# A change to a kernel

A Trainium2 kernel in raw Bass. Each change is traced through the code before it is run; then its result is given, and at the end why.

## The inputs

The reference program's inputs, by name, type and shape:

~~~text
L0_attn_x: float32 [4, 1024, 128]
L0_attn_wq: float32 [128, 128]
L0_attn_wk: float32 [128, 128]
L0_attn_wv: float32 [128, 128]
L0_attn_wo_w: float32 [128, 128]
L0_attn_wo_b: float32 [128]
L0_ffn_gate_w: float32 [128, 8]
L0_ffn_gate_b: float32 [8]
L0_ffn_w1: float32 [8, 128, 512]
L0_ffn_b1: float32 [8, 512]
L0_ffn_w2: float32 [8, 512, 128]
L0_ffn_b2: float32 [8, 128]
L1_attn_Wq: float32 [128, 128]
L1_attn_Wk: float32 [128, 128]
L1_attn_Wv: float32 [128, 128]
L1_attn_Wo: float32 [128, 128]
L1_ffn_w_gate: float32 [352, 128]
L1_ffn_w_up: float32 [352, 128]
L1_ffn_w_down: float32 [128, 352]
~~~

## The kernel

This version passes the check below. Parts that the changes do not touch are left out, as marked.

~~~python
import math
import struct
from contextlib import ExitStack
import concourse.bass as bass
from concourse import mybir
P = 128
HALF = 512
TH = HALF // P
DK = 8
G = 4
NG = 4
T = 8
NH = 2
E, FC = 8, 4
BLK = 16
NB = 4
PHASES = [(0, 0), (0, 1), (1, 0), (0, 2), (1, 1), (0, 3), (1, 2), (1, 3)]
PHASE_OF = {lb: p for p, lb in enumerate(PHASES)}
STEPS = [[(g, qh, kt) for qh in range(NH) for g in range(NG) for kt in range(T)],
         [(g, qh, kt) for qh in range(NH) for g in range(NG) for kt in range(TH * (qh + 1))]]
QUADS = [[(g, qt, kh) for qh in range(NH) for g in range(NG) for qt in range(TH * qh, TH * qh + TH)
          for kh in range(NH if layer == 0 else 1 + qh)] for layer in range(2)]
NT = 2 * T + E - 1
RING = 7
AHEAD = 12
LEAD = 26
W_STEPS, W_FIRST, X_STEPS = 12, 7, 4
POOL_STEPS = 8
class Plan:
    def __init__(self):
        self.slots = []
        self.start = []
        self.place = {}
        at = LEAD + AHEAD
        for layer, b in PHASES:
            self.start.append(at)
            at += len(STEPS[layer])
        self.end = at
        for p, (layer, b) in enumerate(PHASES):
            i = self.start[p]
            for s in STEPS[layer]:
                self.slot(i)["step"] = (p,) + s
                self.slot(i + 1)["pv"] = (p,) + s
                g, qh, kt = s
                if g % 2 and kt == self.kts(p, qh) - 1:
                    self.slot(i + 1)["out"] = (p, g // 2, qh)
                    self.force(i + 2, ("fin", p, g // 2, qh))
                i += 1
            i = self.start[p] - AHEAD
            for q in QUADS[layer]:
                self.slot(i)["quad"] = (p,) + q
                g, qt, kh = q
                if qt % TH == TH - 1 and kh == (NH - 1 if layer == 0 else qt // TH):
                    self.slot(i)["combine"] = (p, g, qt // TH)
                    self.force(i + 1, ("mtr", p, g, qt // TH))
                    self.slot(i + 2)["sp"].append(("rows", p, g, qt // TH))
                i += 1
        self.prepare(0, 0)
        self.weights(12)
        for b in range(2):
            self.slot(LEAD + AHEAD - 2 + 24 * b)["sp"].append(("zero", b))
        for p, (layer, b) in enumerate(PHASES):
            if layer == 0:
                self.finish(p)
                if p:
                    self.tiles(p)
            else:
                self.finish(p)
            if p + 1 < len(PHASES):
                if PHASES[p + 1][0] == 0:
                    self.prepare(p + 1, self.start[p] + 2 if p else self.gated[p] + 2 * T + 2)
                    if p == 0:
                        self.tiles(p)
                else:
                    lead = max(self.start[p], self.done[PHASE_OF[0, PHASES[p + 1][1]]]) + 1
                    self.prepare(p + 1, lead)
        self.number()
    def kts(self, p, qh):
        return T if PHASES[p][0] == 0 else TH * (qh + 1)
    def slot(self, i):
        while len(self.slots) <= i:
            self.slots.append(dict(step=None, pv=None, out=None, quad=None, combine=None, xs=[], act=[],
                                   late=[], pool=[], sp=[], small=[[] for _ in range(4)]))
        return self.slots[i]
    def force(self, i, event):
        self.slot(i)["xs"].append(event)
        return i
    def put(self, i, event, most=0):
        if not most:
            for k in range(3):
                if not self.slot(i + k)["xs"]:
                    return self.force(i + k, event)
            most = 2
        while len(self.slot(i)["xs"]) >= most:
            i += 1
        return self.force(i, event)
    def chain(self, key, i, steps, every=1):
        place = max(self.place.get(key, 0), 4 * i)
        at = []
        for e in steps:
            self.slot(place // 4)["small"][place % 4].append(e)
            at.append(place // 4)
            place += every
        self.place[key] = place
        return at
    done = {}
    def finish(self, p):
        layer, b = PHASES[p]
        for h in range(NH):
            i = self.start[p] + len([s for s in STEPS[layer] if s[1] <= h]) + 2
            if layer == 0:
                self.put(i - 12, ("cT", p, h))
            i = self.put(i, ("of", p, h))
            i = self.put(i + 1, ("fp", p, h))
        self.done[p] = max(self.done.get(p, 0), i + 1)
        if layer == 1:
            self.done[p] = max(self.done[p], self.ffn_done[p] + 1)
            self.slot(self.done[p])["sp"].append(("put", b))
        return i
    ffn_done = {}
    moved = 0
    def tiles(self, p):
        layer, b = PHASES[p]
        i = self.gated[p]
        for c in range(2 * T):
            self.slot(i + 1 + c)["pool"].append(("scatter", p, c))
        first = max(i + 3 + 2 * T, self.moved + 1)
        for n in range(2):
            self.slot(max(i + 1 + 2 * T, self.moved + 1))["sp"].append(("wt", p, n))
            self.slot(max(i + 2 + 2 * T, self.moved + 1))["sp"].append(("xs", p, n))
        to = {0: self.start[1] - 10, 1: self.start[3] - 4, 2: self.start[5] - 4, 3: self.start[6] - 8}[b]
        j = self.put(first, ("y", p, -1))
        self.slot(j + 1)["sp"].append(("xs", p, 2))
        for n in range(NT):
            i = max(j + 1, first + n * (to - first) // NT)
            j = self.put(i, ("unit", p, n), 0 if p else 2)
            j = self.put(j + 1, ("y", p, n), 0 if p else 2)
            self.slot(j + 1)["sp"].append(("ys", p, n))
            if n + 2 < NT:
                self.slot(j + 1)["sp"].append(("wt", p, n + 2))
            if n + 3 < NT:
                self.slot(j + 1)["sp"].append(("xs", p, n + 3))
        self.moved = j + 1
        i = j + 2
        for k in range(2):
            for t in range(T):
                i = max(i, j + 2)
                self.slot(i + t // 2)["pool"].append(("gather", p, k, t))
            i = self.chain("comb", i + T // 2 + 1, [("comb", p, k, h) for h in range(NH)], 2)[-1] + 1
        self.done[p] = max(self.done.get(p, 0), i + 1)
    gated = {}
    def weights(self, i):
        self.chain("w", i, [("wq", k) for k in range(W_FIRST)])
        self.place["w"] = 4 * self.start[0] + 8
        at = self.chain("w", 0, [("wq", k) for k in range(W_FIRST, W_STEPS)], 2)[-1]
        for m in range(3):
            at = self.put(at + 1, ("wT", m))
        self.slot(at + 1)["sp"].append(("ones",))
    def prepare(self, p, at):
        layer, b = PHASES[p]
        if layer == 0 and b:
            self.slot(max(0, at - 3))["sp"].append(("x", b))
        i = self.chain("ln", at, [("stats", p, t) for t in range(0, T, 2)]
                       + [("means", p, t) for t in range(0, T, TH)] + [("var", p)])[-1]
        self.slot(i)["pool"].append(("rstd", p))
        i = self.chain("ln", i + 1, [("norm", p, t) for t in range(0, T, 2)])[-1]
        for h in range(NH):
            i = self.put(i + 1, ("xT", p, h), 3)
        first = i
        for q in (1, 0):
            for h in range(NH):
                if layer == 0:
                    i = self.put(i + 1, ("pj", p, q, h, "a"), 3)
                    i = self.put(i, ("pj", p, q, h, "b"), 3)
                    if p:
                        self.slot(i)["pool"].append(("sum", p, q, h))
                        self.slot(i + 1)["pool"].append(("rem", p, q, h))
                    else:
                        self.slot(i + 1)["small"][3].append(("rem", p, q, h))
                    self.slot(i + 1)["act"].append(("hi", p, q, h))
                    self.slot(i + 1)["late"].append(("mid", p, q, h))
                else:
                    i = self.put(i + 1, ("pj", p, q, h, ""), 3)
                    self.slot(i + 1)["act"].append(("mid", p, q, h))
                self.slot(i + 2)["pool"].append(("lo", p, q, h))
                if q == 0 or h:
                    self.slot(i + (3 if p or q or not h else 10))["sp"].append(("store", p, q, h))
        for h in range(NH):
            for g in range(NG):
                self.slot(i + (6, 8 if p else 11)[h] + g)["sp"].append(("load", p, h, g))
        if layer == 0:
            j = self.put(i + 1 if p else self.start[0] + 2, ("lg", p))
        for h in range(NH):
            i = self.put(i + 1, ("v", p, h))
        if layer == 0:
            j = self.chain("gate", j + 1, [("best", p, t) for t in range(0, T, 2)]
                           + [("which", p, t) for t in range(0, T, 2)] + [("diff", p)])[-1]
            self.slot(j)["late"].append(("gates", p))
            j = self.chain("gate", j + 1, [(k, p) for k in ("soft0", "soft1", "soft2", "hits", "scan", "weigh", "cw")])[-1]
            j = self.put(j + 1, ("rt", p))
            j = self.chain("gate", j + 1, [(k, p) for k in ("need", "round", "ends", "starts", "place", "own",
                                                            "posf", "pos", "past", "upto", "whose")])[-1]
            self.gated[p] = max(i, j)
        else:
            for h in range(NH):
                j = self.chain("fp4", first + 1, [("xq", p, h, k) for k in range(X_STEPS)])[-1]
                i = max(i, self.rounding(j + 1, ("xq", p, h)))
                i = self.put(i + 1, ("xqT", p, h))
            for t in range(T):
                i = self.put(i + 1, ("gu", p, t, 0))
                i = self.put(i, ("gu", p, t, 1))
                j = self.chain("fp4", i + 1, [("hq", p, t, k) for k in range(X_STEPS)])[-1]
                k = self.rounding(j + 1, ("hq", p, t))
                k = self.put(k + 1, ("turn", p, t))
                self.place["pool"] = max(self.place["pool"], k)
                self.ffn_done[p] = self.put(k + 1, ("down", p, t))
                i = max(i, j + 1)
    def rounding(self, i, what):
        i = max(i, self.place.get("pool", 0))
        self.slot(i)["late"].append(("abs",) + what)
        for k in range(0, POOL_STEPS, 2):
            i += 1
            self.slot(i)["pool"].append(("round",) + what + (k,))
        self.place["pool"] = i
        self.place["fp4"] = 4 * (i + 1)
        return i
    def number(self):
        self.steps, self.quads, self.outs, self.mtrs, self.combines, self.masks = {}, {}, {}, {}, {}, {}
        self.xs, self.by, self.fins, self.ring = {}, {}, {}, []
        self.parts, self.parts0, self.pools = {}, {}, {}
        self.at = {"E": {}, "M": {}, "X": {}}
        taken = {"A": 0, "D": 0}
        mid = 0
        for s in self.slots:
            if s["step"] is not None:
                self.steps[s["step"]] = len(self.steps)
                p, g, qh, kt = s["step"]
                if PHASES[p][0] == 1 and kt // TH == qh:
                    self.masks[s["step"]] = len(self.masks)
            if s["quad"] is not None:
                self.quads[s["quad"]] = len(self.quads)
            if s["out"] is not None:
                self.outs[s["out"]] = len(self.outs)
            if s["combine"] is not None:
                self.combines[s["combine"]] = len(self.combines)
            for j in range(4):
                for kind, key, n in (("E", s["step"], self.steps), ("M", s["quad"], self.quads)):
                    if key is not None:
                        k = 4 * n[key] + j
                        self.at[kind][k] = len(self.ring)
                        self.ring.append((kind, k))
            for e in s["xs"]:
                who = "D" if e[0] in ("pj", "lg", "rt", "mtr", "fin", "gu", "down", "fp") else "A"
                k = len(self.xs)
                self.xs[e] = k
                self.by[e] = (who, taken[who])
                taken[who] += 1
                self.at["X"][k] = len(self.ring)
                self.ring.append(("X", e))
                if e[0] == "fin":
                    self.fins[e[1:]] = len(self.fins)
                if e[0] == "mtr":
                    self.mtrs[e[1:]] = len(self.mtrs)
                if e[0] == "pj" and e[4] != "a":
                    self.parts[e[1:4]] = len(self.parts)
                    if e[4] == "b":
                        self.parts0[e[1:4]] = len(self.parts0)
            s["pool"].sort(key=lambda e: e[0] in ("scatter", "gather"))
            for e in s["pool"]:
                if e[0] == "round" and e[-1] == POOL_STEPS - 2:
                    self.pools[e[1:-1]] = len(self.pools)
    def bank(self, kind, k):
        return self.at[kind][k] % RING
PLAN = Plan()
def two_layer_block(nc, x, wqa0, wqb0, wka0, wkb0, wv0, wo0, gate_w, gate_b, w1, b1, w2, b2wo,
                    wq1, wk1, wv1, wo1, wg, wu, wd, rope_c, rope_s, ident_d, diag_d, expert_d, out,
                    scratch):
    f32, bf16, u32 = mybir.dt.float32, mybir.dt.bfloat16, mybir.dt.uint32
    ALU, ACT, X = mybir.AluOpType, mybir.ActivationFunctionType, mybir.AxisListType.X
    plan = PLAN
    B, S, D = x.shape
    H = NG * G
    F = w1.shape[2]
    F1 = wg.shape[0]
    FC1 = -(-F1 // P)
    FL = F1 - (FC1 - 1) * P
    SCALE = 1.0 / math.sqrt(DK)
    EPS = 1e-5
    VC = DK + 1
    VW = 3 * VC
    OW = 32
    MROW = 6 * DK
    ROWS = MROW + 2
    NEG = -1e30
    ONES = struct.unpack("f", struct.pack("I", 0x3F803F80))[0]
    NX = 3
    SPLIT, SHIFT = 2.0 ** 22 + 1.0, 1.5 * 2.0 ** 22
    WHOLE = 1.5 * 2.0 ** 23
    ctx = ExitStack()
    with ctx:
        def sb(name, shape, dt=f32):
            return ctx.enter_context(nc.sbuf_tensor(name, shape, dt))
        def ps(name, width):
            return ctx.enter_context(nc.psum_tensor(name, [P, width], f32))
        def sem(name):
            return ctx.enter_context(nc.semaphore(name))
        names = ["wqa0", "wqb0", "wka0", "wkb0", "wv0", "wo0", "wq1", "wk1", "wv1", "wo1"]
        W = {n: sb("s_" + n, [P, D]) for n in names}
# ... lines 309 to 335 left out
        stats = sb("stats", [P, T, 6])
        mv = sb("mv", [P, T, 2])
        var = sb("var", [P, T])
# ... lines 339 to 343 left out
        QX = [sb(f"QX{i}", [P, NH, H // 2, HALF], bf16) for i in range(2)]
        KX = [sb(f"KX{i}", [P, H // 2, S], bf16) for i in range(2)]
        VX = [sb(f"VX{i}", [P, T, H // 2 * VW]) for i in range(2)]
        PR = sb("PR", [P, 2, G * HALF])
# ... lines 348 to 367 left out
        before = sb("before", [P, E * 2 * T + E])
# ... lines 369 to 371 left out
        posf = sb("posf", [P, 2 * T])
        at = [sb(f"at{i}", [P, 2 * T], u32) for i in range(2)]
        past = sb("past", [P, NT, E])
        upto = sb("upto", [P, NT])
        whose = [sb(f"whose{i}", [P, NT], u32) for i in range(2)]
        cw = [sb(f"cw{i}", [P, T, E + 1]) for i in range(2)]
        cT = sb("cT", [E + 1, HALF])
# ... lines 379 to 382 left out
        hq = sb("hq", [P, F1])
        NBK = (2 * FC1 * D + F1) // BLK
# ... lines 385 to 387 left out
        xqT = sb("xqT", [P, S])
# ... lines 389 to 415 left out
        def keys(t, h, lo, hi, rows):
            r = 64 * (h % 2)
            return t[r:r + rows, h // 2, lo:hi]
        def queries(t, h, lo, hi, rows):
            r = 64 * (h % 2)
            return t[r:r + rows, lo // HALF, h // 2, lo % HALF:(hi - 1) % HALF + 1]
        xs = [nc.dram_tensor(f"rows_in{i}", (NT * P, D), f32, kind="Internal").ap() for i in range(2)]
        ys = [nc.dram_tensor(f"rows_out{i}", (NT * P, D), f32, kind="Internal").ap() for i in range(2)]
# ... lines 424 to 427 left out
        PARTS = ((0, 0, 1, 1, 0, 2), (0, 1, 0, 1, 2, 0))
# ... lines 429 to 434 left out
]
# ... lines 436 to 444 left out
        def tile(p, n):
            return NT * PHASES[p][1] + n
        def tile_before(N, k):
            return PHASE_OF[0, (N - k) // NT], (N - k) % NT
        def values(p, h, kt):
            g, j = h // G, h % G
            at_ = VW * (G * (g // 2) + j) + VC * (g % 2)
            return VX[p % 2][:, kt, at_:at_ + 2 * VC]
        def mm(dst, lhsT, rhs, start=True, stop=True, **kw):
            return nc.tensor.matmul(dst, lhsT, rhs, start=start, stop=stop, **kw)
        def turn(dst, src):
            return nc.tensor.transpose(dst, src, ident[0:src.shape[0], 0:src.shape[0]])
        def copy(dst, src):
            return nc.scalar.activation(dst, src, ACT.Copy)
        def flat(t, i):
            return t[:, TH * i:TH * i + TH, :].rearrange("p t d -> p (t d)")
        def blocks(t):
            return t.rearrange("p (n k) -> p n k", k=BLK)
        def wide(t, n):
            return t[:, 0:n // BLK].rearrange("p (n o) -> p n o", o=1).to_broadcast([P, n // BLK, BLK])
        def bank(e):
            return ring[plan.bank("X", plan.xs[e])]
        def filled(e):
            return plan.xs[e] + 1
        def freed(e):
            who, k = plan.by[e]
            return s_freed[who], k + 1
        def turned(N):
            return yx[(N + 1) % 2][:, D:D + P]
        def sums(n):
            return hid[n % 2][:, :] if n in (2, 3) else ra[:, n % 2, :]
        def left(n):
            return oT[n % 2][:, :] if n in (2, 3) else rb[:, n % 2, :]
        def quantized(w):
            if w[0] == "xq":
                return flat(xn[1], w[2]), flat(xn[1], w[2]), HALF
            return hs[:, :], hq[:, :], F1
        with nc.Block() as block:
            @block.sync
            def _(sp):
# ... lines 485 to 494 left out
                for dst, src in loads_d:
                    sp.dma_start(dst, src).then_inc(s_wD, 16)
                sp.wait_ge(s_wD, 16 * len(loads_d))
                for s in plan.slots:
                    for e in s["sp"]:
# ... lines 500 to 507 left out
                        if e[0] == "ones":
                            sp.wait_ge(s_x, filled(("wT", 2)))
                            for o in range(2):
                                r = 64 * o + MROW
# ... lines 512 to 522 left out
                        if e[0] == "load":
                            _, p, qh, g = e
                            if g == 0:
# ... lines 526 to 531 left out
                                if p >= 2:
                                    sp.wait_ge(s_e, 4 * (plan.steps[(p - 2,) + STEPS[PHASES[p - 2][0]][-1]] + 1))
                            hs_ = slice(G // 2 * g, G // 2 * g + G // 2)
                            for o in range(2):
# ... lines 536 to 542 left out
                        if e[0] == "rows":
                            _, p, g, qh = e
                            sp.wait_ge(*freed(("mtr", p, g, qh)))
                            for o in range(2):
                                for a in range(2):
# ... lines 548 to 552 left out
                        if e[0] == "wt":
# ... lines 554 to 557 left out
                            if N >= 2:
                                sp.wait_ge(*freed(("unit",) + tile_before(N, 2)))
                                sp.wait_ge(s_x, filled(("y",) + tile_before(N, 2)))
                            ex = sp.value_load(whose[b % 2][0:1, n:n + 1], min_val=0, max_val=E - 1)
# ... lines 562 to 567 left out
                        if e[0] == "xs":
# ... lines 569 to 571 left out
                            if N >= 2:
                                P_, n_ = tile_before(N, 2)
                                sp.wait_ge(s_x, filled(("y", P_, n_ - 1)))
                            sp.dma_start(xg[N % 2][:, :], xs[b % 2][P * n:P * n + P, :]).then_inc(s_xg[N % 2], 16)
                        if e[0] == "ys":
                            _, p, n = e
# ... lines 578 to 583 left out
                        if e[0] == "put":
                            b = e[1]
                            p = PHASE_OF[1, b]
                            sp.wait_ge(*freed(max([("fp", p, NH - 1), ("down", p, T - 1)], key=plan.xs.get)))
                            sp.dma_start(out_v[b], xr[b % NX][:, :, :]).then_inc(s_out[b], 16)
                for b in range(B):
                    sp.wait_ge(s_out[b], 16)
                for q in range(3):
                    sp.wait_ge(s_scr[q], 96 * len(PHASES))
                for g in range(NG):
                    sp.wait_ge(s_op[g], 64 * len(PHASES))
                    sp.wait_ge(s_oq[g], 32 * len(PHASES))
                sp.wait_ge(s_row, 64 * len(plan.mtrs))
                for i in range(2):
                    sp.wait_ge(s_ys[i], 16 * (NT * B // 2))
                    sp.wait_ge(s_wt[i], 48 * (NT * B // 2))
            @block.gpsimd
            def _(pool):
# ... lines 602 to 604 left out
                for i in range(2):
                    nc.gpsimd.memset(cw[i][:, :, :], 1.0).then_inc(s_pre, 1)
                nc.gpsimd.memset(KX[0][:, :, :].rearrange("p h n -> p (h n)").bitcast(f32), ONES).then_inc(s_pre, 1)
                def clear(i):
                    v3 = VX[i][:, :, :].rearrange("p t (n w) -> p (t n) w", w=VW)
                    nc.gpsimd.memset(v3[:, :, DK:VW:2 * VC], 1.0).then_inc(s_pre, 1)
                    nc.gpsimd.memset(v3[:, :, VC:2 * VC], 0.0).then_inc(s_pre, 1)
# ... lines 612 to 619 left out
                rounds = lows = 0
                def pace(s, late=False):
                    if s["pv"] is not None and not late:
                        pool.wait_ge(s_pv, plan.steps[s["pv"]] + 1)
                    elif s["quad"] is not None:
                        pool.wait_ge(s_mr, 4 * (plan.quads[s["quad"]] + 1))
                for s in plan.slots:
                    for e in s["pool"]:
                        if e[0] == "rstd":
                            p = e[1]
                            pool.wait_ge(s_var, p + 1)
                            nc.gpsimd.tensor_tensor(rstd[:, :], var[:, :], minus_half[:, :], ALU.pow).then_inc(s_rstd, 1)
                        if e[0] in ("sum", "rem", "lo"):
                            _, p, q, h = e
                            n = plan.parts[p, q, h]
                            half = slice(HALF * h, HALF * h + HALF)
                        if e[0] == "sum":
                            pool.wait_ge(*freed(("pj", p, q, h, "b")))
                            nc.gpsimd.tensor_tensor(sums(n), sums(n), left(n),
                                                    ALU.add).then_inc(s_sum, 1)
# ... lines 640 to 678 left out
                        if e[0] == "round":
# ... lines 680 to 683 left out
                            for k in (k0, k0 + 1):
# ... lines 685 to 687 left out
                                if k == 1:
                                    pool.wait_ge(s_pl, rounds)
                                    if w[0] == "hq" and w[2]:
                                        pool.wait_ge(s_x, filled(("turn", w[1], w[2] - 1)))
                                    ins = nc.gpsimd.tensor_scalar(dst, b_, SPLIT, None, ALU.mult)
                                if k in (2, 3):
# ... lines 694 to 711 left out
            def _(act):
                act.wait_ge(s_set, 1)
                copy(warm[:, :], minus_half[:, 0:1])
                def exps(s, js):
# ... lines 716 to 720 left out
                    if n >= 2:
                        act.wait_ge(s_pv, n - 1)
                    for j in js:
                        k = 4 * n + j
                        act.wait_ge(s_e, k + 1)
                        nc.scalar.activation(PR[:, n % 2, HALF * j + off:HALF * j + HALF],
                                             ring[plan.bank("E", k)][:, off:HALF], ACT.Exp,
                                             scale=SCALE).then_inc(s_ex, 1)
                for i, s in enumerate(plan.slots):
# ... lines 730 to 742 left out
                    for e in s["act"]:
# ... lines 744 to 746 left out
                        if e[0] == "hi":
                            if p:
                                act.wait_ge(s_scr[2 if q else h], 96 * p)
                            act.wait_ge(s_sum, plan.parts0[p, q, h] + 1)
                            copy(parts[:, q, 0, half], sums(n)).then_inc(s_hi, 1)
                        else:
                            act.wait_ge(*freed(("pj", p, q, h, "")))
                            copy(parts[:, q, 1, half], left(n)).then_inc(s_mid, 1)
                    exps(s, (2, 3))
                    for e in s["xs"]:
                        if plan.by[e][0] == "A" or (e[0] == "gu" and e[3] == 0) or (e[0] == "pj" and e[4] == ""):
                            act.wait_ge(s_x, filled(e))
                        src = bank(e)
                        if e[0] == "xT":
# ... lines 761 to 763 left out
                        if e[0] == "pj" and e[4] == "":
                            _, p, q, h, _ = e
                            if p:
                                act.wait_ge(s_scr[2 if q else h], 96 * p)
                            copy(parts[:, q, 0, HALF * h:HALF * h + HALF], src[:, :]).then_inc(s_hi, 1)
                        if e[0] == "v":
                            _, p, h = e
                            if p < 2:
                                act.wait_ge(s_pre, (6, 8)[p])
                            if p >= 2:
                                act.wait_ge(s_pv, plan.steps[(p - 2,) + STEPS[PHASES[p - 2][0]][-1]] + 1)
                            dst = VX[p % 2][:, TH * h:TH * h + TH, :].rearrange("p t (m j w) -> p (t m) j w", j=G, w=VW)
                            v4 = src[:, :].rearrange("p (u g j w) -> p u g j w", g=2, j=G, w=DK)
                            copy(dst[:, :, :, 0:DK], v4[:, :, 0])
                            copy(dst[:, :, :, 2 * VC:2 * VC + DK], v4[:, :, 1]).then_inc(s_freed["A"], 1)
                        if e[0] == "cT":
                            copy(cT[:, :], src[0:E + 1, :]).then_inc(s_freed["A"], 1)
                        if e[0] == "y":
                            N, n = tile(*e[1:]), e[2]
                            if N >= 2 and n >= 0:
                                act.wait_ge(s_ys[N % 2], 16 * (N // 2))
                            c = slice(D if n < 0 else 0, D if n == NT - 1 else D + P)
                            copy(yx[N % 2][:, c], src[:, c]).then_inc(s_freed["A"], 1)
                        if e[0] == "unit":
                            N = tile(*e[1:])
                            if N == 0:
                                act.wait_ge(s_rem, 4)
                            if N >= 2:
                                act.wait_ge(s_x, filled(("y",) + tile_before(N, 2)))
                            for fc in range(FC):
                                ins = nc.scalar.activation(hid[N % 2][:, P * fc:P * fc + P], src[:, P * fc:P * fc + P],
                                                           ACT.Relu, bias=b1r[N % 2][:, fc:fc + 1])
                            ins.then_inc(s_freed["A"], 1)
                        if e[0] == "xqT":
                            copy(xqT[:, HALF * e[2]:HALF * e[2] + HALF], src[:, :]).then_inc(s_freed["A"], 1)
                        if e[0] == "gu":
                            _, p, t, up = e
# ... lines 801 to 803 left out
                            if t or b:
                                was = (p, t - 1) if t else (PHASE_OF[1, b - 1], T - 1)
                                act.wait_ge(*freed(("gu",) + was + (0,)))
                            nc.scalar.activation(th[:, :], src[:, 0:F1], ACT.Tanh, scale=0.5).then_inc(s_th, 1)
                        if e[0] == "turn":
# ... lines 809 to 818 left out
                    for e in s["late"]:
                        if e[0] == "mid":
                            _, p, q, h = e
                            n = plan.parts[p, q, h]
                            act.wait_ge(s_rem, plan.parts0[p, q, h] + 1)
                            copy(parts[:, q, 1, HALF * h:HALF * h + HALF], left(n)).then_inc(s_mid, 1)
                        if e[0] == "gates":
                            act.wait_ge(s_dv, PHASES[e[1]][1] + 1)
                            nc.scalar.activation(ev[:, :], dv[:, :], ACT.Exp).then_inc(s_ev, 1)
                        if e[0] == "abs":
                            n = plan.pools[e[1:]]
                            width = quantized(e[1:])[2]
                            act.wait_ge(s_yq, n + 1)
                            nc.scalar.activation(bq[:, 0:width], yq[:, 0:width], ACT.Abs).then_inc(s_ab, 1)
            @block.tensor
            def _(pe):
                pe.wait_ge(s_wA, 16 * len(loads_a))
                def vacant(kind, k):
                    r = plan.at[kind][k] - RING
                    if r >= 0:
                        was, of = plan.ring[r]
                        if was == "E":
                            pe.wait_ge(s_ex, of + 1)
                        if was == "M":
                            pe.wait_ge(s_mr, of + 1)
                        if was == "X":
                            pe.wait_ge(*freed(of))
                def products(s, pair):
                    step, quad = s["step"], s["quad"]
# ... lines 848 to 881 left out
                for s in plan.slots:
# ... lines 883 to 904 left out
                    for e in s["xs"]:
# ... lines 906 to 912 left out
                        if e[0] == "pj":
                            _, p, q, h, part = e
                            layer, b = PHASES[p]
                            pe.wait_ge(*freed(("xT", p, h)))
                            if layer:
                                pe.wait_ge(s_wD, 16 * len(loads_d))
                            src = flip
                            ins = mm(dst[:, :], W["w" + "qk"[q] + part + str(layer)][:, :],
                                     src[:, HALF * h:HALF * h + HALF])
                        if e[0] == "lg":
                            p = e[1]
                            pe.wait_ge(s_wB, 16 * len(loads_b))
                            pe.wait_ge(*freed(("xT", p, NH - 1)))
                            for t in range(T):
                                ins = mm(dst[:, E * t:E * t + E], flip[:, P * t:P * t + P], gw[:, :])
                        if e[0] == "v":
                            _, p, h = e
                            layer, b = PHASES[p]
                            pe.wait_ge(s_wB, 16 * len(loads_b))
                            src = flip
                            for t in range(TH):
# ... lines 934 to 950 left out
                        if e[0] == "unit":
                            N = tile(*e[1:])
# ... lines 953 to 956 left out
                        if e[0] == "y":
# ... lines 958 to 961 left out
                            if n >= 0:
                                pe.wait_ge(*freed(("unit",) + e[1:]))
                                for fc in range(FC):
                                    ins = mm(dst[:, 0:D], hid[N % 2][:, P * fc:P * fc + P],
# ... lines 966 to 976 left out
                        if e[0] == "of":
                            _, p, h = e
                            pe.wait_ge(*freed(("fin", p, NG // 2 - 1, h)))
                            for t in range(TH):
                                ins = turn(dst[:, P * t:P * t + P], otok[:, t, :])
                        if e[0] == "fp":
                            _, p, h = e
                            layer = PHASES[p][0]
                            pe.wait_ge(*freed(("of", p, h)))
                            if layer == 0:
                                pe.wait_ge(s_wC, 16 * len(loads_c))
                                pe.wait_ge(*freed(("cT", p, h)))
                            for t in range(TH):
                                ins = mm(dst[:, P * t:P * t + P], ofT[:, P * t:P * t + P], W["wo" + str(layer)][:, :],
# ... lines 991 to 993 left out
                        if e[0] == "xqT":
                            _, p, h = e
                            pe.wait_ge(s_rd, plan.pools["xq", p, h] + 1)
                            for t in range(TH):
                                ins = turn(dst[:, P * t:P * t + P], xn[1][:, TH * h + t, :])
                        if e[0] == "gu":
                            _, p, t, up = e
                            pe.wait_ge(*freed(("xqT", p, NH - 1)))
                            ins = mm(dst[:, 0:F1], xqT[:, P * t:P * t + P], (wgT, wuT)[up][:, :])
                        if e[0] == "turn":
                            _, p, t = e
                            pe.wait_ge(s_rd, plan.pools["hq", p, t] + 1)
                            for c in range(FC1):
                                w = min(P, F1 - P * c)
                                ins = turn(dst[0:w, P * c:P * c + P], hq[:, P * c:P * c + w])
                        if e[0] == "down":
                            _, p, t = e
                            pe.wait_ge(*freed(("turn", p, t)))
                            for c in range(FC1):
                                w = min(P, F1 - P * c)
# ... lines 1014 to 1026 left out
            def _(dve):
# ... lines 1028 to 1030 left out
                def own():
                    if counted:
                        dve.wait_ge(s_dve, counted)
                def count(ins):
                    nonlocal counted
                    counted += 1
                    ins.then_inc(s_dve, 1)
                def link(ins):
                    count(ins)
                    own()
# ... lines 1041 to 1086 left out
                ROUTING = ("soft0", "soft1", "soft2", "hits", "scan", "need", "round", "ends", "starts", "place", "own",
                           "posf", "pos", "past", "upto", "whose", "weigh", "cw")
                def small_step(e):
# ... lines 1090 to 1104 left out
                    if kind == "var":
                        own()
                        v.tensor_scalar(var[:, :], mv[:, :, 1], EPS, None, ALU.add).then_inc(s_var, 1)
                    if kind == "norm":
                        dve.wait_ge(s_rstd, p + 1)
                        if e[2] == 0 and b:
                            was = PHASE_OF[layer, b - 1]
                            dve.wait_ge(s_x, filled((("xT", "xqT")[layer], was, NH - 1)))
                            if layer == 0:
                                dve.wait_ge(s_sc[b - 1], 16 * 2 * T)
# ... lines 1115 to 1139 left out
                    if kind == "hits":
# ... lines 1141 to 1144 left out
                        if b:
                            dve.wait_ge(s_x, filled(("rt", PHASE_OF[0, b - 1])))
                        own()
                        for i in range(2):
# ... lines 1149 to 1197 left out
                    if kind == "whose":
                        own()
                        if b >= 2:
                            last = tile(PHASE_OF[0, b - 2], NT - 1)
                            for N in (last - 1, last):
                                dve.wait_ge(s_wt[N % 2], 48 * (N // 2 + 1))
                        v.tensor_scalar(whose[b % 2][:, :], upto[:, :], E - 1.0, None, ALU.min).then_inc(s_pos, 1)
                    if kind == "weigh":
                        own()
                        count(v.tensor_tensor(
                            past[:, :, :].rearrange("p n e -> p (n e)")[:, 0:P].rearrange("p (e c) -> p e c", e=E), hit[:, :].rearrange("p (e c) -> p e c", e=E),
                            pr[b % 2][:, :, :].rearrange("p i t -> p (i t)").rearrange("p (o c) -> p o c", o=1
                                                                                   ).to_broadcast([P, E, 2 * T]),
                            ALU.mult))
                    if kind == "cw":
                        own()
                        if b >= 2:
                            dve.wait_ge(s_x, filled(("cT", PHASE_OF[0, b - 2], NH - 1)))
                        w4 = past[:, :, :].rearrange("p n e -> p (n e)")[:, 0:P].rearrange("p (e i t) -> p i t e", e=E, i=2)
                        v.tensor_tensor(cw[b % 2][:, :, 0:E], w4[:, 0], w4[:, 1], ALU.add).then_inc(s_cw, 1)
                    if kind == "comb":
                        _, p, i, h = e
                        b = PHASES[p][1]
                        if h == 0:
                            dve.wait_ge(s_yg[i], 16 * T * (b + 1))
                            dve.wait_ge(s_xn, T * (p + 1))
                        own()
                        for t in range(TH * h, TH * h + TH):
                            ins = v.scalar_tensor_tensor(xr[b % NX][:, t, :], yg[:, D * t:D * t + D], pr[b % 2][:, i, t:t + 1],
                                                         xr[b % NX][:, t, :], ALU.mult, ALU.add)
                            if t == T - 1:
                                ins.then_inc(s_comb, 1)
                                dve.wait_ge(s_comb, 2 * b + i + 1)
                            else:
                                count(ins)
                    if kind == "rem":
                        _, p, q, h = e
                        n = plan.parts[p, q, h]
                        dve.wait_ge(s_hi, n + 1)
                        v.tensor_tensor(left(n), sums(n), parts[:, q, 0, HALF * h:HALF * h + HALF],
                                        ALU.subtract).then_inc(s_rem, 1)
                    if kind == "wq":
                        own()
                        if e[1] == 0:
                            dve.wait_ge(s_raw, 16 * len(loads_raw))
                        ins = weight_step(e[1])
                        if e[1] == W_STEPS - 1:
                            ins.then_inc(s_wq, 1)
                        else:
                            count(ins)
                    if kind in ("xq", "hq"):
                        w, k = e[:-1], e[-1]
                        n = plan.pools[w]
                        src, _, width = quantized(w)
                        nb = width // BLK
# ... lines 1253 to 1266 left out
                        if k == 3:
                            if kind == "xq":
                                dve.wait_ge(s_x, filled(("xT",) + w[1:]))
                            v.scalar_tensor_tensor(blocks(yq[:, 0:width]), blocks(src), 1.0 - 2.0 ** -22,
                                                   wide(ri, width), ALU.mult, ALU.mult).then_inc(s_yq, 1)
                for s in plan.slots:
# ... lines 1273 to 1286 left out
                    for e in s["xs"]:
# ... lines 1288 to 1316 left out
                        if e[0] == "fin":
# ... lines 1318 to 1320 left out
                            if g == 0 and (p or qh):
                                dve.wait_ge(s_x, filled(("of", p if qh else p - 1, 1 - qh)))
                            for i in range(2):
                                dst = otok[:, :, G * DK * (2 * g + i):G * DK * (2 * g + i) + G * DK]
# ... lines 1325 to 1327 left out
                        if e[0] == "gu":
# ... lines 1329 to 1331 left out
                            else:
                                dve.wait_ge(s_th, T * PHASES[p][1] + t + 1)
                                dve.wait_ge(s_yq, plan.pools["hq", p, t])
                                ins = v.scalar_tensor_tensor(hs[:, :], th[:, :], 1.0, src[:, 0:F1], ALU.add, ALU.mult)
                        if e[0] in ("down", "fp"):
# ... lines 1337 to 1342 left out
                            ins = v.tensor_tensor(dst, dst, src[:, 0:D] if e[0] == "down" else src[:, :], ALU.add)
# ... lines 1344 to 1351 left out
def kernel(**inputs):
# ... lines 1353 to 1356 left out
    D, S, E = 128, 1024, 8
    turned = lambda w: np.ascontiguousarray(w.T)
    twice = lambda w, i: turned(np.concatenate([w[i::2], w[i::2]], axis=0))
    pos = np.arange(S, dtype=np.float32)[:, None]
# ... lines 1361 to 1386 left out
    for name, v in arrays.items():
        v = arrays[name] = np.ascontiguousarray(v)
        args.append(nc.dram_tensor("in_" + name, v.shape, mybir.dt.from_np(v.dtype), kind="ExternalInput").ap())
    out = nc.dram_tensor("out_0", a["L0_attn_x"].shape, mybir.dt.float32, kind="ExternalOutput").ap()
    scratch = nc.dram_tensor("scratch", (2, 2, 16, 6, 8, S), mybir.dt.bfloat16, kind="Internal").ap()
# ... lines 1392 to 1395 left out
~~~

## The check

Each version is built for the chip and then run in the instruction-level simulator with its race detector on. The run must end, and the outputs must be finite and agree with the reference within bounds. A version can fail by a data race, a semaphore race, a deadlock, NaN or inf, wrong values, a read of memory that it has not written, or a refusal by the build. The simulator fills memory that was never written with NaN and refuses most reads of bytes that still belong to an earlier tile.

## Change 1, to the kernel above

~~~diff
--- before.py
+++ after.py
@@ -26,6 +26,11 @@
 LEAD = 26
 W_STEPS, W_FIRST, X_STEPS = 12, 7, 4
 POOL_STEPS = 8
+ON_VECTOR = ("pj", "lg", "rt", "mtr", "fin", "gu", "down", "fp")
+HEAVY = {"unit": 24, "y": 6, "turn": 11, "xT": 10, "v": 11, "cT": 10, "xqT": 10, "of": 10, "wT": 10,
+         "pj": 11, "mtr": 8, "fin": 15, "gu": 8, "down": 5, "fp": 11, "lg": 5, "rt": 5}
+SMALL = {"stats": 9, "means": 10, "norm": 12, "best": 5, "which": 8, "hits": 7, "comb": 12, "rem": 11, "wq": 15,
+         "xq": 9, "hq": 6}
 class Plan:
     def __init__(self):
         self.slots = []
@@ -68,7 +73,7 @@
                 self.finish(p)
             if p + 1 < len(PHASES):
                 if PHASES[p + 1][0] == 0:
-                    self.prepare(p + 1, self.start[p] + 2 if p else self.gated[p] + 2 * T + 2)
+                    self.prepare(p + 1, self.start[p] - 20 if p else self.gated[p] + 2 * T + 2)
                     if p == 0:
                         self.tiles(p)
                 else:
@@ -82,22 +87,31 @@
             self.slots.append(dict(step=None, pv=None, out=None, quad=None, combine=None, xs=[], act=[],
                                    late=[], pool=[], sp=[], small=[[] for _ in range(4)]))
         return self.slots[i]
+    def busy(self, i, who):
+        s = self.slot(i)
+        xs = sum(HEAVY[e[0]] for e in s["xs"] if (e[0] in ON_VECTOR) == (who == "D"))
+        return xs + (sum(SMALL.get(e[0], 3) for q in s["small"] for e in q) if who == "D" else
+                     6 * (len(s["act"]) + len(s["late"])) + (10 if s["out"] else 0))
     def force(self, i, event):
         self.slot(i)["xs"].append(event)
         return i
     def put(self, i, event, most=0):
         if not most:
-            for k in range(3):
-                if not self.slot(i + k)["xs"]:
-                    return self.force(i + k, event)
+            who = "D" if event[0] in ON_VECTOR else "A"
+            for room in (14, 99):
+                for k in range(3):
+                    if not self.slot(i + k)["xs"] and self.busy(i + k, who) + min(HEAVY[event[0]], room) <= room:
+                        return self.force(i + k, event)
             most = 2
         while len(self.slot(i)["xs"]) >= most:
             i += 1
         return self.force(i, event)
-    def chain(self, key, i, steps, every=1):
+    def chain(self, key, i, steps, every=1, room=0):
         place = max(self.place.get(key, 0), 4 * i)
         at = []
         for e in steps:
+            while room and self.busy(place // 4, "D") and self.busy(place // 4, "D") + SMALL.get(e[0], 3) > room:
+                place = 4 * (place // 4 + 1)
             self.slot(place // 4)["small"][place % 4].append(e)
             at.append(place // 4)
             place += every
@@ -146,7 +160,7 @@
             for t in range(T):
                 i = max(i, j + 2)
                 self.slot(i + t // 2)["pool"].append(("gather", p, k, t))
-            i = self.chain("comb", i + T // 2 + 1, [("comb", p, k, h) for h in range(NH)], 2)[-1] + 1
+            i = self.chain("comb", i + T // 2 + 1, [("comb", p, k, h) for h in range(T // 2)], 2 if p in (1, 3) else 1)[-1] + 1
         self.done[p] = max(self.done.get(p, 0), i + 1)
     gated = {}
     def weights(self, i):
@@ -160,10 +174,11 @@
         layer, b = PHASES[p]
         if layer == 0 and b:
             self.slot(max(0, at - 3))["sp"].append(("x", b))
+        room = 18 if 3 <= p <= 6 else 0
         i = self.chain("ln", at, [("stats", p, t) for t in range(0, T, 2)]
-                       + [("means", p, t) for t in range(0, T, TH)] + [("var", p)])[-1]
+                       + [("means", p, t) for t in range(0, T, TH)] + [("var", p)], 1, room)[-1]
         self.slot(i)["pool"].append(("rstd", p))
-        i = self.chain("ln", i + 1, [("norm", p, t) for t in range(0, T, 2)])[-1]
+        i = self.chain("ln", i + 1, [("norm", p, t) for t in range(0, T, 2)], 1, room)[-1]
         for h in range(NH):
             i = self.put(i + 1, ("xT", p, h), 3)
         first = i
@@ -203,13 +218,13 @@
             self.gated[p] = max(i, j)
         else:
             for h in range(NH):
-                j = self.chain("fp4", first + 1, [("xq", p, h, k) for k in range(X_STEPS)])[-1]
+                j = self.chain("fp4", first + 1, [("xq", p, h, k) for k in range(X_STEPS)], 1, room)[-1]
                 i = max(i, self.rounding(j + 1, ("xq", p, h)))
                 i = self.put(i + 1, ("xqT", p, h))
             for t in range(T):
                 i = self.put(i + 1, ("gu", p, t, 0))
                 i = self.put(i, ("gu", p, t, 1))
-                j = self.chain("fp4", i + 1, [("hq", p, t, k) for k in range(X_STEPS)])[-1]
+                j = self.chain("fp4", i + 1, [("hq", p, t, k) for k in range(X_STEPS)], 1, 16 if p < 7 else 0)[-1]
                 k = self.rounding(j + 1, ("hq", p, t))
                 k = self.put(k + 1, ("turn", p, t))
                 self.place["pool"] = max(self.place["pool"], k)
@@ -250,7 +265,7 @@
                         self.at[kind][k] = len(self.ring)
                         self.ring.append((kind, k))
             for e in s["xs"]:
-                who = "D" if e[0] in ("pj", "lg", "rt", "mtr", "fin", "gu", "down", "fp") else "A"
+                who = "D" if e[0] in ON_VECTOR else "A"
                 k = len(self.xs)
                 self.xs[e] = k
                 self.by[e] = (who, taken[who])
@@ -1222,7 +1237,7 @@
                             dve.wait_ge(s_yg[i], 16 * T * (b + 1))
                             dve.wait_ge(s_xn, T * (p + 1))
                         own()
-                        for t in range(TH * h, TH * h + TH):
+                        for t in (2 * h, 2 * h + 1):
                             ins = v.scalar_tensor_tensor(xr[b % NX][:, t, :], yg[:, D * t:D * t + D], pr[b % 2][:, i, t:t + 1],
                                                          xr[b % NX][:, t, :], ALU.mult, ALU.add)
                             if t == T - 1:
~~~

### Trace

1. Hunks in order.
 - Tables `ON_VECTOR`, `HEAVY` and `SMALL` are added.
 - `prepare(p + 1)` before phases 3 and 5 starts at `start[p] - 20` instead of `start[p] + 2`.
 - `busy` is added, and `put` prefers lightly loaded slots.
 - `chain` gains `room`.
 - `comb` is split in four (every 2 places for p 1 and 3, else 1).
 - ln, xq and hq chains get rooms of 18 or 16.
 - `who` uses the tuple.
 - The comb loop covers `(2 * h, 2 * h + 1)`.
 No buffer, bank count or semaphore is new; what moves is the order on each queue.

2. Python side. The event kinds given to `force` or `put` are cT, of, fp, y, unit, wT, xT, pj, lg, v, rt, xqT, gu, turn, down, fin and mtr. All have a `HEAVY` key. `SMALL.get` has a default. The `chain` loop stops at a slot with `busy` 0 or enough room. In `put`, unit (24) with room 14 needs an empty load, then the 99 pass takes it, then `most = 2`. No exception, no endless loop. `ON_VECTOR` equals the old tuple.

3. comb. h runs 0..3, t covers 0,1 / 2,3 / 4,5 / 6,7. The wait on `s_yg[i]` stays at h = 0, first in chain order. `t == T - 1` is met once, at h = 3, so `s_comb` still reaches `2 * b + i + 1`. The other seven go through `count`. Each piece starts with `own()`. All rows are added once; closed.

4. Slot numbers. Layer 0 has 64 steps, layer 1 has 48, so `start` = 38, 102, 166, 214, 278, 326, 390, 438. `prepare(3)` moves from 168 to 146, `prepare(5)` from 280 to 258.

5. Is `x` of b = 3 asked for before `put` of b = 0? Both use `xr[0]` (NX = 3). The load is at slot 255 on SP. `put` is at `done[2]`. `gated[0]` is about 49, so the tiles of phase 0 end near 121 and its combs near 134. `prepare(2)` begins near 137. Its xq roundings end near 153, and hq begins near 157. With room 16 each of 8 tiles takes about 7 to 10 slots, so `down` ends near 220 to 237. That precedes 255, so SP does not wait on its own later DMA.

6. Does xT of phase 3 overwrite `flip` before v of phase 2? `v(2)` falls near 146 to 150. For phase 3, stats, means and norm under room 18 take at least eight slots from 146, so xT is at 154 or later. For phases 4 and 5: `done[1]` is about 226 to 230, pj(4) near 245, v(4) near 250, and xT(5) is at 266 or later. The order holds.

7. The dangerous waits are those on phase p - 2. ACT at v does `act.wait_ge(s_pv, plan.steps[(p - 2,) + ...] + 1)`. For p = 3 that is the last pv of phase 1, slot 166. It needs exps of step slot 165 from the same ACT queue. If v(3,0) stood well before 165, ACT would wait for itself. The minimum with empty slots is stats 146, norm 150..153, xT 154, 155, pj 156..159, v about 161: too early. So the room rule must be run.

8. DVE load for p = 3. Slot 146 has mtr (8), so one stat (17). Slot 147 takes two. Slot 148 has one, and a mean would make 19. Around 149 the four xq of phase 2 give 36 and block. Slot 150 takes one mean. Slot 151 has fin (15) and blocks. Slot 152 takes mean and var. norm costs 12, so any slot with mtr, gu or two hq (8, 8, 12) exceeds 18. 153 takes one; 154 (mtr), 155 and 156 (gu), 157 and 158 (hq) are refused; about 159 takes one, 160 to 162 refuse, 163 takes the third, and the fourth is near 165. xT falls near 167, pj up to about 171, v near 173. This is after 166; ACT's wait is met by earlier work. The exact slots rest on estimates of step 5, with about seven slots of slack.

9. The same for p = 5; the target is 278. Slot 258 has mtr, so one stat; 259 takes two, 260 one, 261 and 262 the means and var. The gu and hq of phase 4 begin about 264. norm is refused at 263 (fin), 264, 265, 266, 267, goes in near 268, 269, 273 and 276. xT is then near 277, pj to 282, v near 284. If phase 4 ran some seven slots later, v could come to about 277, which is marginal. Its start is bound by `done[1]`: the last unit of phase 1 is aimed at 206, y by 211, combs near 217 and 224, so 231 is a late value. The suspicion closes, by the estimate only.

10. SP's `load` waits `s_e` for the last step of p - 2 (slots 165 and 277). The load stands at `i + 6` after the last pj. Even the empty-slot minimum gives 159 + 6 = 165 and 271 + 6 = 277. PE needs nothing of SP behind that point for those steps. Closed.

11. norm(3) waits `s_sc[1]`; the scatters of phase 1 stand near 89 to 105 on the pool queue, before it. norm(5) waits on those of phase 3, queued before about 225. `whose(5)` waits on `wt` of the last tiles of phase 1, near 205, before about 290. `pr[1]` and `at[1]` are rewritten near 290, after combs and gathers of phase 1 near 225. Closed.

12. Lateness: does room push `load` past the quads? For p = 4 loads end near 256, quads start 266. For p = 6 `prepare` is near 341, loads near 369, quads 378. p = 7 keeps room 0; it starts near 400 to 404, loads near 424, quads 426 with h = 0 first. Tight but in order.

13. hs reuse. gu(t+1) is put after `i = max(i, j + 1)`, with j the last hq slot even when room spreads the chain. The wait `s_yq >= plan.pools["hq", p, t]` is then met by earlier DVE work. The steps that write `yq` still stand in later slots than the former rounding, because `place["fp4"]` is `4 * (i + 1)`. `parts` numbers follow pj slot order, and pj(2) precedes pj(3).

14. Left out are parts of the bodies of exps and products, some xr waits, and the store and load addresses. Nothing printed shows a fault. The riskiest access is the VX write of v(3) and v(5), ordered by the `s_pv` wait and kept from self-deadlock by the room-18 spacing. The forecast is a pass; the leading alternative is a deadlock there.

Verdict before the run: it passes the check (chance of passing: 77 in 100).

### Result

The version passed the check.

## Why change 1 passed

A near version deadlocked:

~~~text
DeadlockException: Deadlock detected!
simulate(): machine quiescent with 13 timeline(s) still parked — deadlock:
  Core 0: PE waits for SP, SP waits for DVE, DVE waits for PE.
  Core 0: PE is stuck at I-12254 (EventSemaphore, just before kernel.py:470): s_op0 (Sem138) is 64 and must be >= 128. SP I-476 (DMACopy, kernel.py:554) would add 16, but comes 6 instructions after I-468, where SP is stuck; 27 more instructions would add to it.
  Core 0: SP is stuck at I-468 (DMACopy, kernel.py:566): s_xD (Sem122) is 30 and must be >= 31. DVE I-24768 (TensorCopy, kernel.py:1332) would add 1, but comes 7 instructions after I-24756, where DVE is stuck; 233 more instructions would add to it.
[cut]
~~~

From that version to this one (the hunks that bear on the fault; 3 others are left out):

~~~diff
--- before.py
+++ after.py
@@ -175,5 +175,5 @@
         if layer == 0 and b:
             self.slot(max(0, at - 3))["sp"].append(("x", b))
-        room = 0 if p in (0, 2) else 16
+        room = 18 if 3 <= p <= 6 else 0
         i = self.chain("ln", at, [("stats", p, t) for t in range(0, T, 2)]
                        + [("means", p, t) for t in range(0, T, TH)] + [("var", p)], 1, room)[-1]
~~~

The tight place is SP's in-order queue around the change from phase 0 to phase 1. The `load` entry that feeds the first phase 1 quad must stand before any `rows` entry whose `mtr` PE reaches only after that quad.

Phase 0 quads fill slots 26 to 89, so the last `mtr` is at 90 and its `rows` at 91. Phase 1 quads start at 90. In this version `room = 18 if 3 <= p <= 6 else 0` leaves phase 1 at room 0. With `gated[0]` about 49, `prepare(1)` starts about 67, its last `pj` is near 75 and its loads run from about 81 to 86.

The near version had `room = 0 if p in (0, 2) else 16`. One stat (9) or one norm (12) then fits per slot, and slots with `fin` or `fp` refuse the larger steps. The first load slips to about 91 or later.

Its message fits. `s_op0` is 64, exactly phase 0's share, and 28 instructions still to come are the other seven phases' four each. SP is stuck on `s_xD`, likely in `rows` for `("mtr", 0, 3, 1)`, ahead of that load. DVE waits for PE, and PE waits for the load. The rule is from the code and the message: an entry behind a blocked wait on SP is never issued.

On a chip. No chip run of this version is shown, and a pass in the simulator leaves that open.

The trace in hindsight. The forecast was right. Steps 7 to 9 closed one real risk of the change, ACT waiting at `v` for its own later exps; the pass settles their estimated slots enough, as it does the lateness estimates of step 12. But step 12 asked about late loads only for p = 4, 6 and 7. It never asked it of p = 1, where the near version broke and where about five slots separate the last load from the `rows` at 91. Steps 5, 8, 9 and 12 rest on estimated slots. The PE wait on `s_op` is in left-out lines and shows only in the message.

To carry over. When a scheduling limit such as `room` spreads a chain, recompute for every phase it applies to the slot of the DMA that feeds the next phase, and compare it with the first consumer and with every blocking wait ahead of it on the same in-order issuing queue.
